# A change to a kernel

A Trainium2 kernel in raw Bass. Each change is traced through the code before it is run; then its result is given, and at the end why.

## The inputs

From the reference program:

~~~python
kernel_name = 'mk_metaformer_d2_conv_nhwc768_r2_d189d4'
~~~

The reference program's inputs, by name, type and shape:

~~~text
x: float32 [1, 32, 32, 384]
L0_conv_qkv_w: float32 [384, 1152]
L0_conv_qkv_b: float32 [1152]
L0_conv_proj_w: float32 [384, 384]
L0_conv_proj_b: float32 [384]
L0_conv_rel_pos_h: float32 [63, 32]
L0_conv_rel_pos_w: float32 [63, 32]
L0_ffn_Wr: float32 [384, 8]
L0_ffn_br: float32 [8]
L0_ffn_Wgu: float32 [8, 384, 768]
L0_ffn_bgu: float32 [8, 768]
L0_ffn_Wd: float32 [8, 384, 384]
L0_ffn_bd: float32 [8, 384]
L1_conv_w_qkv: float32 [640, 384]
L1_conv_w_out: float32 [384, 384]
L1_ffn_Wg_s: float32 [1, 384, 768]
L1_ffn_Wu_s: float32 [1, 384, 768]
L1_ffn_Wd_s: float32 [1, 768, 384]
L1_ffn_Wg_r: float32 [8, 384, 768]
L1_ffn_Wu_r: float32 [8, 384, 768]
L1_ffn_Wd_r: float32 [8, 768, 384]
L1_ffn_W_router: float32 [384, 8]
L1_ffn_expert_bias: float32 [8]
~~~

## The kernel

This version passes the check below. Parts that the changes do not touch are left out, as marked.

~~~python
from contextlib import ExitStack
import concourse.bass as bass
from concourse import mybir
F32 = mybir.dt.float32
F32R = mybir.dt.float32r
I32 = mybir.dt.int32
U32 = mybir.dt.uint32
ACT = mybir.ActivationFunctionType
ALU = mybir.AluOpType
AX = mybir.AxisListType
P = 128
GRID = 32
T = GRID * GRID
NT = T // P
C = 384
KC = C // P
D = 32
G = P // D
QK_SCALE = D ** -0.5
REL_SCALE = D ** 0.5
BANK = 512
HALF = T // BANK
WIN = 7
MASKED = -float(2 ** 100)
E = 8
# ... lines 26 to 31 left out
        self.eng, self.sem, self.n, self.off = eng, sem, 0, None
    def value(self):
        return self.n if self.off is None else self.off + self.n
    def wait(self, ins):
        self.n += 1
        ins.then_inc(self.sem, 1)
        self.eng.wait_ge(self.sem, self.value())
    def enter(self, turn, per_turn):
        self.first, self.per = self.n, per_turn
# ... lines 41 to 47 left out
        self.layer, self.I, self.slots = layer, inner, slots
        self.IC = inner // P
        self.blocks = ROUTED_BLOCKS
        self.blocks_before = layer * ROUTED_BLOCKS
def build(nc, x, qkv_w, qk_b, v_b, proj_w, proj_b, rel_both, Wr0, br0, Wgu0, bgu0, Wd0, bd0,
          w_qkv1, w_out1, Wg_s, Wu_s, Wd_s, Wg_r, Wu_r, Wd_r, Wr1, br1, out):
    ctx = ExitStack()
    base = [nc.sbuf_base + (-nc.sbuf_base) % 64]
# ... lines 56 to 65 left out
    with ctx:
        def sem(name):
            return ctx.enter_context(nc.semaphore(name))
        X = sb("X", [P, NT, C])
        lane = base[0]
        Xn = sb("Xn", [P, NT, C])
        expS = nc.alloc_sbuf_tensor_at("expS", [P, 4, 2 * BANK], F32, offset=lane)
        k_part0 = nc.alloc_sbuf_tensor_at("k_part0", [P, 2, 2, T], F32R, offset=lane)
        base[0] = lane + 4 * 4 * 2 * BANK
        XnT = sb("XnT", [P, KC, T])
        ident = sb("ident", [P, P])
        before = sb("before", [P, P])
        ones = sb("ones", [P, P])
        stats = sb("stats", [P, NT, 6])
        mv = sb("mv", [P, NT, 2])
        var_eps = sb("var_eps", [P, NT])
        std = sb("std", [P, NT])
        rstd = sb("rstd", [P, NT])
        router_w = sb("router_w", [P, 2, KC, E])
        router_b = sb("router_b", [P, 2])
        mask_const = nc.alloc_sbuf_tensor_at("mask_const", [P, T], F32, offset=base[0])
        logits_t = sb("logits_t", [P, T])
# ... lines 88 to 91 left out
        logits = sb("logits", [P, NT, E])
        top8 = sb("top8", [P, NT, 8])
        top8i = sb("top8i", [P, NT, 8], U32)
# ... lines 95 to 122 left out
        nmax = sb("nmax", [P, KC, G * NT])
        nmax_part = sb("nmax_part", [P, 2, G, NT // HALF])
        attT = XnT
        arena = base[0]
        STACK = 4 * G * T
# ... lines 128 to 135 left out
        PARTS = 4 * KC * 6 * T
        QA = [[at("QA00", [P, G, T], PARTS, F32R), at("QA01", [P, G, T], 0, F32R)]]
        KS = [[at("KS00", [P, G, T], PARTS + STACK, F32R), at("KS01", [P, G, T], STACK, F32R)]]
        QB = [[at("QB00", [P, G, T], PARTS + 2 * STACK, F32R), at("QB01", [P, G, T], 2 * STACK, F32R)]]
# ... lines 140 to 143 left out
        Wproj = [at("Wproj0", [P, KC, C], PARTS + 3 * STACK)]
# ... lines 145 to 180 left out
        base[0] = shared_base
# ... lines 182 to 186 left out
        PS = ctx.enter_context(nc.psum_tensor("PS", [P, 8, BANK], F32))
# ... lines 188 to 195 left out
        const_in = sem("const_in")
# ... lines 197 to 202 left out
        wproj_in = sem("wproj_in")
        x_biased = sem("x_biased")
# ... lines 205 to 211 left out
        var_ready = sem("var_ready")
        std_ready = sem("std_ready")
        xn_ready = sem("xn_ready")
        xT_psum = sem("xT_psum")
        xT_act = sem("xT_act")
        xT_dve = sem("xT_dve")
# ... lines 218 to 220 left out
        parts_stored = sem("parts_stored")
        k_stored = sem("k_stored")
        a_in = [sem("a_in0"), sem("a_in1")]
        b_in = [sem("b_in0"), sem("b_in1")]
# ... lines 225 to 228 left out
        max_done = sem("max_done")
# ... lines 230 to 235 stand in the diff
        added_dve = sem("added_dve")
        added_pool = sem("added_pool")
        sums_psum = sem("sums_psum")
        weighted_copied = sem("weighted_copied")
        sums_copied = sem("sums_copied")
        inverted = sem("inverted")
        normalised = sem("normalised")
        proj_psum = sem("proj_psum")
        proj_dve = sem("proj_dve")
        xs_zeroed = sem("xs_zeroed")
        zero_ready = sem("zero_ready")
        logits_psum = sem("logits_psum")
        logits_act = sem("logits_act")
        route_psum = sem("route_psum")
# ... lines 250 to 261 left out
        shared_psum = sem("shared_psum")
# ... lines 263 to 284 left out
        B_DMAS = [[16, 4, 4], [5, 5, 4]]
        W_LOAD = [16 * 4, 16 * 3]
        W_BEFORE = [0, E * W_LOAD[0]]
        PARTS_STORED = KC - 1
        K_DMAS = 2 * G
        def placed(dmas, layer, c):
            return 16 * sum(dmas[la][ch] for la in range(2) for ch in range(KC)
                            if (la, ch) <= (layer, c) and ch % 2 == c % 2)
# ... lines 293 to 304 left out
        EARLY_JOBS = [KC, KC + 1]
# ... lines 306 to 326 left out
        def rel_views(kind, lo, a, bank):
            src = PS[:, bank, 0:4 * KC * GRID].rearrange("p (r c n) -> p c r n", r=4, c=KC)
# ... lines 329 to 331 left out
        U = [len(units(0)), len(units(1))]
        PV_BEFORE = [0, KC * U[0]]
        TILES = G * NT // HALF
        BLOCKS = KC * HALF
        def pieces(hb):
            return TILES * HALF if 0 < hb < BLOCKS else TILES
# ... lines 338 to 344 stand in the diff
            return (0, T) if layer == 0 else (max(qt - 1, 0) * P, min(qt + 2, NT) * P)
        def pieces_at(hb, v):
            n, count = TILE_UNITS[hb // BLOCKS], pieces(hb)
            return range(count * v // n, count * (v + 1) // n) if v < n else range(0)
        def exp_tile(layer, c, u):
            n = (U[0] * c + u) % 3 if layer == 0 else u % 2
            return expS2[:, :, :] if n == 2 else expS[:, 2 * n:2 * n + 2, :]
# ... lines 352 to 363 stand in the diff
            return hb // HALF % KC, j // (NT // HALF), hb % HALF * (NT // HALF) + j % (NT // HALF)
        def piece_place(hb, i):
            if hb % BLOCKS == 0:
# ... lines 367 to 534 left out
        def _(pool):
# ... lines 536 to 583 left out
            for layer in range(2):
                if layer == 0:
                    pool.wait_ge(bias_in, 16 * 2)
                    pool.wait_ge(xn_ready, NT)
                    pool.tensor_tensor(X[:, :, :], X[:, :, :],
                                       p_bias[:, :].rearrange("p (a c) -> p a c", a=1).broadcast_to([P, NT, C]),
                                       ALU.add).then_inc(x_biased, 1)
                    for t in range(NT):
                        pool.wait_ge(v_copied, t + 1)
                        pool.tensor_tensor(V[:, t, :], V[:, t, :], v_bias[:, :], ALU.add).then_inc(v_biased, 1)
                if layer:
                    pool.wait_ge(job_dve, job_number(1, "k", 0))
                    for dst, src in ((KS[1][0][0:D], k_part(1, 0, False)), (KS[1][0][3 * D:P], k_part(1, 0, True))):
                        for g in range(G):
                            pool.dma_start(dst[:, g, :].bitcast(F32), src[D * g:D * g + D].bitcast(F32)).then_inc(k_in[1], 16)
# ... lines 599 to 605 stand in the diff
                        pool.wait_ge(sums_psum, hb - 1)
                    if v > 1:
                        pool.wait_ge(added_pool, adds_through(hb, v) - 1)
                    for pair in range(2):
# ... lines 610 to 612 left out
                        heads = slice(g0 % 2 * BANK, 2 * BANK)
                        acc = exp_acc[:, hb % 2, g0:2 * pair + 2, :].rearrange("p g n -> p (g n)")
                        pool.wait_ge(exp_done, 2 * (PER_HALF * hb + v) + pair + 1)
                        older = exp_tile(0, c, u - 1)[:, pair, heads] if v == 1 else acc
                        last = pool.tensor_tensor(acc, older, exp_tile(0, c, u)[:, pair, heads], ALU.add)
                    last.then_inc(added_pool, 1)
                def normalise(hb, cuts):
                    n = BANK // cuts
                    sums, weighted = norm_buffers(hb)
                    pool.wait_ge(weighted_copied, hb + 1)
                    for i in range(cuts):
                        pool.wait_ge(inverted, normalised_before(hb) + i + 1)
                        at_half = hb % HALF * BANK + i * n
                        pool.tensor_tensor(attT[:, hb // HALF % KC, at_half:at_half + n], weighted[:, i * n:(i + 1) * n],
                                           sums[:, i * n:(i + 1) * n], ALU.mult).then_inc(normalised, 1)
                for hb in range(BLOCKS * layer, BLOCKS * (layer + 1)):
# ... lines 629 to 635 stand in the diff
                pool.wait_ge(sums_psum, BLOCKS * (layer + 1))
                def load_weights(gate_up, down, dst_gu, dst_d, done):
                    for n, src in enumerate(gate_up):
                        width = 2 * m.I // len(gate_up)
                        pool.dma_start(dst_gu[:, :, n * width:(n + 1) * width],
                                       src.rearrange("(k p) n -> p k n", p=P)).then_inc(done, 16)
                    pool.dma_start(dst_d, down.rearrange("(k p) n -> p k n", p=P)).then_inc(done, 16)
                def expert(e, slot):
# ... lines 644 to 646 left out
                    if layer == 0:
                        pool.dma_start(bgu[:, slot, :], bgu0[bass.ds(e, 1)].rearrange("a n -> (a n)").partition_broadcast(P)).then_inc(w_in, 16)
# ... lines 649 to 655 stand in the diff
                    expert(q, q)
                if layer:
                    for f in range(m.IC):
# ... lines 659 to 664 left out
                for k in range(TOP):
                    for t in range(NT):
                        pool.indirect_dma_start(
                            xs[:, :], bass.IndirectOffsetOnAxis(ap=row_i[:, k, t:t + 1], axis=0),
# ... lines 669 to 675 stand in the diff
                    done = pool.value_load(end_i[layer][0:1, bass.ds(q, 1)], min_val=1, max_val=m.blocks)
                    pool.wait_ge(w_in, (q * W_LOAD[layer] + W_BEFORE[layer]))
                    pool.wait_ge(y_dve, done + m.blocks_before)
                    expert(q, q % m.slots)
                for par in range(2):
                    pool.wait_ge(y_stored[par], 16 * (layer + 1) * ((m.blocks + 1 - par) // 2))
                for t in range(NT):
                    if t >= 4 or layer:
                        pool.wait_ge(added, NT * layer + max(t - 3, 0))
                    for k in range(TOP):
                        pool.indirect_dma_start(
                            got[:, t % 4, k, :], None, ys[:, :],
# ... lines 688 to 709 stand in the diff
                if layer == 0:
                    act.wait_ge(qk_bias_in, 16)
                for n, (kind, a, b) in enumerate(jobs(layer)):
                    act.wait_ge(job_psum, JOBS[0] * layer + n + 1)
                    bank = job_bank(layer, n)
                    cols = slice(b * BANK, (b + 1) * BANK)
                    if kind == "q":
# ... lines 717 to 720 left out
                        else:
                            act.activation(q_part(1, a, False)[:, cols], PS[:, bank, :], ACT.Copy).then_inc(hi_act, 1)
                        continue
                    if kind == "k":
# ... lines 725 to 729 left out
                        else:
                            act.activation(k_part(1, a, False)[:, cols], PS[:, bank, :], ACT.Copy).then_inc(hi_act, 1)
                        continue
# ... lines 733 to 745 stand in the diff
                def unit_exp(c, unit, lo, hi, pair):
                    act.wait_ge(score_psum, unit * 2 + (2 * base + c * (2 * U[layer]) + pair + 1))
                    number = c * U[layer] + unit
                    if pair == 0 and layer:
                        act.wait_ge(pv_done, base + number - 1)
# ... lines 751 to 757 stand in the diff
                    act.activation(exp_tile(layer, c, unit)[:, pair, :].rearrange("p (b n) -> p b n", b=2)[:, :, lo:hi],
                                   PS[:, 2 * pair:2 * pair + 2, lo:hi], ACT.Exp, scale=QK_SCALE).then_inc(exp_done, 1)
# ... lines 760 to 763 left out
                def buffers_free(hb):
                    kept = 2 if layer == 0 else 1
                    if hb >= kept:
                        act.wait_ge(normalised, normalised_before(hb - kept + 1))
                def copy_weighted(hb):
                    c, half = hb // HALF % KC, hb % HALF
                    act.wait_ge(pv_done, base + U[layer] * c + U[layer] // 2 * (half + 1))
# ... lines 771 to 782 stand in the diff
                for c in range(KC):
                    for unit, (half, kt, lo, hi) in enumerate(units(layer)):
                        v = unit % per_half
# ... lines 786 to 799 stand in the diff
                def round_weights(chunks):
# ... lines 801 to 805 left out
                for half in range(HALF):
                    cols = slice(half * BANK, (half + 1) * BANK)
                    if layer:
                        if half:
                            act.wait_ge(xT_dve, 2 * (2 * layer + 2))
                        for kc in range(KC):
# ... lines 812 to 818 stand in the diff
                act.wait_ge(gap_ready, layer + 1)
                act.activation(weight[:, 1, :], gap[:, :], ACT.Exp).then_inc(exp_gap, 1)
                if layer:
                    round_weights(range(3, m.IC))
                o = m.blocks_before
                if layer:
                    for n in range(HALF * m.IC):
                        act.wait_ge(shared_psum, n + 1)
# ... lines 827 to 862 left out
                all_blocks(act, step)
# ... lines 864 to 885 stand in the diff
                if t % (NT // 2) == NT // 2 - 1:
                    st.wait(last)
            for layer in range(2):
# ... lines 889 to 896 left out
                for n, (kind, a, b) in enumerate(jobs(layer)):
                    bank = job_bank(layer, n)
                    cols = slice(b * BANK, (b + 1) * BANK)
# ... lines 900 to 911 left out
                def maxima(hb, some):
                    for i in some:
# ... lines 914 to 917 left out
                        if hb == 0:
                            src, dst = PS[:, bank:bank + 2, :], nmax[:, c, NT * g + qt:NT * g + qt + 1]
                        elif layer == 0:
                            src, dst = PS[:, bank, :], nmax_part[:, i % HALF, g, qt % (NT // HALF):qt % (NT // HALF) + 1]
                        else:
                            src, dst = PS[:, bank, 0:hi - lo], nmax[:, c, NT * g + qt:NT * g + qt + 1]
                        dve.tensor_reduce(dst, src, axis=AX.XY if hb == 0 else AX.X,
                                          op=ALU.max, negate=True).then_inc(max_done, 1)
                def merge(hb):
                    c, half = hb // HALF % KC, hb % HALF
                    dst = nmax[:, c, :].rearrange("p (g h n) -> p g h n", g=G, h=HALF)[:, :, half, :]
# ... lines 929 to 975 stand in the diff
                        cols = slice(half * BANK, (half + 1) * BANK)
                        for kc in range(KC):
                            dve.wait_ge(xn_hi_ready, KC * half + kc + 1)
# ... lines 979 to 991 stand in the diff
                for k in range(TOP):
                    last = dve.tensor_tensor(chosen[:, k],
                                             iota_e[:, :].rearrange("p (a e) -> p a e", a=1).broadcast_to([P, NT, E]),
                                             top_f[:, :, k:k + 1].broadcast_to([P, NT, E]), ALU.is_equal)
                st.wait(last)
                dve.tensor_tensor(picked[:, :, :], chosen[:, 0], chosen[:, 1], ALU.add).then_inc(picked_ready, 1)
                dve.wait_ge(exp_gap, layer + 1)
                st.wait(dve.tensor_scalar(weight[:, 0, :], weight[:, 1, :], 1.0, None, ALU.add))
                st.wait(dve.reciprocal(weight[:, 0, :], weight[:, 0, :]))
# ... lines 1001 to 1005 left out
                for r, shift in enumerate((1, 2, 4)):
                    src, dst = tile_cum[r], tile_cum[r + 1]
# ... lines 1008 to 1119 left out
        def _(pe):
            pe.wait_ge(ident_ready, 1)
            def run_jobs(layer, first, end):
                pe.wait_ge(wq_in[layer], 16)
                for n, (kind, a, b) in list(enumerate(jobs(layer)))[first:end]:
                    bank = job_bank(layer, n)
                    if layer == 0 and n >= LATE_JOBS + 2:
                        evacuated(pe, layer, n - 2)
                    elif n >= 8:
                        evacuated(pe, layer, n - 8)
                    if kind in ("q", "k"):
                        if layer == 0 and kind == "k" and (a, b) == (0, 0):
                            pe.wait_ge(wk_in, 16)
                        col = (0 if kind == "q" else C) + a * P
                        for kc in range(KC):
                            last = pe.matmul(PS[:, bank, :], Wqkv[layer][:, kc, col:col + P], XnT[:, kc, b * BANK:(b + 1) * BANK],
                                             start=kc == 0, stop=kc == KC - 1)
                    else:
                        if a == 0 and kind == "relh":
                            evacuated(pe, layer, HALF * KC - 1)
                            pe.wait_ge(rel_ready, 1)
                        for r in range(4):
                            i = 4 * a + r
                            rhs = (q32[:, :, i * GRID:(i + 1) * GRID] if kind == "relh" else
                                   q32[:, :, :].rearrange("p c (h w) -> p c h w", w=GRID)[:, :, :, i])
                            table = rel_diff[:, i] if kind == "relh" else relw_bd[:, i:i + GRID, :]
                            last = pe.matmul(PS[:, bank, r * KC * GRID:(r + 1) * KC * GRID].rearrange("p (c n) -> p c n", c=KC),
                                             table.rearrange("p j g -> p (j g)"), rhs, start=r == 0, stop=r == 3, skip_group_check=True)
# ... lines 1148 to 1173 stand in the diff
                v_col, v_width = (2 * C, C) if layer == 0 else (C + P, P)
                njobs = len(jobs(layer))
# ... lines 1176 to 1186 left out
                def max_piece(hb, i):
# ... lines 1188 to 1192 left out
                    if hb % BLOCKS == 0:
                        if i >= 3:
# ... lines 1195 to 1201 stand in the diff
                        last = pe.matmul(PS[:, bank + (k - lo) // BANK, 0:n], QA[layer][c % 2][:, g, qt * P:(qt + 1) * P],
                                         KS[layer][c % 2][:, g, k:k + n], start=True, stop=True)
                    last.then_inc(max_psum, 1)
                def maxima_rows(hb):
                    if 0 < hb < BLOCKS:
# ... lines 1207 to 1224 stand in the diff
                        g = 2 * pair + j
                        keys = KS[layer][c % 2][:, g, kt * P:(kt + 1) * P]
                        queries = slice(half * BANK + lo, half * BANK + hi)
# ... lines 1228 to 1232 left out
                def probabilities(c, u, g):
                    half, kt, lo, hi = units(layer)[u]
                    return exp_tile(layer, c, u)[:, g // 2, (g % 2) * BANK + lo:(g % 2) * BANK + hi]
                def weighted(c, u):
                    half, kt, lo, hi = units(layer)[u]
                    first, last_one = u % (U[layer] // 2) == 0, (u + 1) % (U[layer] // 2) == 0
                    pe.wait_ge(exp_done, 2 * (PV_BEFORE[layer] + U[layer] * c + u + 1))
                    if first and (layer or c or half):
                        pe.wait_ge(weighted_copied, 2 * (KC * layer + c) + half)
                    for g in range(G):
                        vcol = P * c + D * g if layer == 0 else D * g
                        last = pe.matmul(PS[D * g:D * g + D, 6, lo:hi], V[:, kt, vcol:vcol + D], probabilities(c, u, g),
                                         start=first, stop=last_one, skip_group_check=True)
                    last.then_inc(pv_done, 1)
# ... lines 1247 to 1254 stand in the diff
                    if last_one:
# ... lines 1256 to 1273 stand in the diff
                for i in range(TILES):
                    max_piece(first_block, i)
# ... lines 1276 to 1283 left out
                for c in range(KC):
                    for u in range(U[layer]):
                        half, v = u // (U[layer] // 2), u % (U[layer] // 2)
                        coming = first_block + HALF * c + half + 1
                        last_block = coming == first_block + BLOCKS
                        some = [] if last_block else list(pieces_at(coming, v))
                        per = 2 if layer == 0 else 1
                        if some and some[0] == 0 and half == 1:
                            pe.wait_ge(a_in[(c + 1) % 2], placed(A_DMAS, layer, c + 1))
# ... lines 1293 to 1297 left out
                        if v == ROWS_AT[layer] and not last_block:
                            maxima_rows(coming)
                        if after[0] < KC:
# ... lines 1301 to 1306 stand in the diff
                        elif v == 1 and (c or half):
# ... lines 1308 to 1329 stand in the diff
                    pe.matmul(PS[:, 7, 0:NT * E], before[:, :], pk, start=True, stop=True)
                    pe.matmul(PS[:, 7, NT * E:2 * NT * E], ones[:, :], pk, start=True, stop=True).then_inc(rank_psum, 1)
# ... lines 1332 to 1334 left out
                else:
                    for n in range(HALF * m.IC):
                        half, f = n // m.IC, n % m.IC
                        cols = slice(half * BANK, (half + 1) * BANK)
# ... lines 1339 to 1440 left out
~~~

## The check

Each version is built for the chip and then run in the instruction-level simulator with its race detector on. The run must end, and the outputs must be finite and agree with the reference within bounds. A version can fail by a data race, a semaphore race, a deadlock, NaN or inf, wrong values, a read of memory that it has not written, or a refusal by the build. The simulator fills memory that was never written with NaN and refuses most reads of bytes that still belong to an earlier tile. The race detector takes semaphore waits and drains, with what follows from them, as order. Queue order serves between TensorE's matmuls and transposes, except in the row-tile case below; on another engine it does not order a compute instruction's write after an earlier compute instruction's read, whatever the distance. It also counts as data races, when nothing orders them, two engines on one PSUM bank and 32-partition quadrant, reads included; two matmuls from different row tiles of one tiling mode into one bank and quadrant; and two Pool instructions in which different Q7 cores both read or both write the same 16 partitions, the cores being counted from each operand's start partition. A wait on an engine's compute instruction covers its earlier compute instructions. Most reads of SBUF or PSUM bytes last written under another tensor's name are refused, padding included.

## Change 1, to the kernel above

~~~diff
--- before.py
+++ after.py
@@ -230,6 +230,7 @@
         max_merged = sem("max_merged")
         nmax_psum = sem("nmax_psum")
         nmax_act = sem("nmax_act")
+        nmax_dve = sem("nmax_dve")
         score_psum = sem("score_psum")
         exp_done = sem("exp_done")
         pv_done = sem("pv_done")
@@ -338,7 +339,6 @@
         def max_before(hb):
             return sum(pieces(n) for n in range(hb))
         TAIL_CUTS = 4
-        SUMS_AT = [2, 0]
         TILE_UNITS = [6, 3]
         ROWS_AT = [6, 3]
         def keys_of(layer, qt):
@@ -352,12 +352,29 @@
         def norm_buffers(hb):
             return (sum_exp2, weighted_exp2) if hb < BLOCKS and hb % 2 else (sum_exp, weighted_exp)
         PER_HALF = U[0] // HALF
+        POOL_ALL = 4
+        DIRECT = 2
         def adds_of(hb):
-            return PER_HALF - 1 if hb < BLOCKS - 1 else PER_HALF - 2
+            return PER_HALF - 1 if hb < BLOCKS - 1 else PER_HALF - 1 - DIRECT
         def adds_through(hb, v):
             return sum(adds_of(n) for n in range(hb)) + min(max(v, 1), adds_of(hb))
-        def dve_heads(hb):
-            return 1 if hb < BLOCKS - 1 else 2
+        def dve_adds_through(hb, v):
+            skipped = lambda n: POOL_ALL if n < BLOCKS - 1 else 0
+            return (sum(adds_of(n) - skipped(n) for n in range(hb))
+                    + max(min(max(v, 1), adds_of(hb)) - skipped(hb), 0))
+        def dve_heads(hb, v):
+            if hb == BLOCKS - 1:
+                return 2
+            return 0 if v <= POOL_ALL else 1
+        PROJ_V = [{5: (0, 1), 6: (2, 3)}, {3: (0, 1), 4: (2, 3)}]
+        RESIDUAL_V = [{6: (0, 1), 7: (2, 3)}, {4: (0, 1)}]
+        RECIP_V = [6, 4]
+        RECIP_V_LAST = [2, 1]
+        NORM_V_LAST = 3
+        ROUTE_BANK = [6, 1]
+        PROJ_BANK = [4, 5, 4, 5, 0, 1, 2, 3]
+        def xt_bank(n, half, kc):
+            return ([4, 5, 6], [7, 0, 1])[half][kc] if n % 2 else 3 * half + kc
         def normalised_before(hb):
             return (BLOCKS - 1 + TAIL_CUTS) * (hb // BLOCKS) + hb % BLOCKS
         def tile_of(hb, j):
@@ -599,7 +616,7 @@
                 def accumulate(hb, v):
                     if v == 0 or v > adds_of(hb):
                         return
-                    c, u, first = hb // HALF, hb % HALF * PER_HALF + v, dve_heads(hb)
+                    c, u, first = hb // HALF, hb % HALF * PER_HALF + v, dve_heads(hb, v)
                     if v == 1 and hb == 0:
                         pool.wait_ge(parts_stored, 16 * PARTS_STORED)
                     if v == 1 and hb >= 2:
@@ -629,7 +646,9 @@
                     if layer == 0:
                         for v in range(PER_HALF):
                             accumulate(hb, v)
-                    if hb > BLOCKS * layer:
+                            if hb == BLOCKS - 1 and v == NORM_V_LAST:
+                                normalise(hb - 1, 1)
+                    if hb > BLOCKS * layer and hb != BLOCKS - 1:
                         normalise(hb - 1, 1)
                 normalise(BLOCKS * (layer + 1) - 1, TAIL_CUTS)
                 m = moes[layer]
@@ -649,7 +668,7 @@
                         pool.dma_start(bd[:, slot, :], bd0[bass.ds(e, 1)].rearrange("a n -> (a n)").partition_broadcast(P)).then_inc(w_in, 16)
                 if layer:
                     load_weights([Wg_s, Wu_s], Wd_s, shared_gu[:, :, :], shared_d[:, :, :], shared_in)
-                early = 1 if layer else m.slots
+                early = 1 if layer else m.slots - 1
                 for q in range(early):
                     if q:
                         pool.wait_ge(w_in, W_BEFORE[layer] + q * W_LOAD[layer])
@@ -669,7 +688,8 @@
                             Xn[:, t, :], None).then_inc(scattered, 16)
                 for q in range(early, m.slots):
                     pool.wait_ge(w_in, W_BEFORE[layer] + q * W_LOAD[layer])
-                    pool.wait_ge(shared_psum, HALF * m.IC)
+                    if layer:
+                        pool.wait_ge(shared_psum, HALF * m.IC)
                     expert(q, q)
                 pool.wait_ge(tables_ready, layer + 1)
                 with pool.Fori(m.slots, E) as q:
@@ -688,22 +708,23 @@
                             bass.IndirectOffsetOnAxis(ap=row_i[:, k, t:t + 1], axis=0)).then_inc(got_in[t % 4], 16)
         @block.scalar
         def _(act):
+            def root(n, half):
+                act.wait_ge(var_ready, 2 * n + half + 1)
+                tiles = slice(NT // 2 * half, NT // 2 * (half + 1))
+                act.activation(std[:, tiles], var_eps[:, tiles], ACT.Sqrt).then_inc(std_ready, 1)
             def ln_and_transposes(n):
-                def root(half):
-                    act.wait_ge(var_ready, 2 * n + half + 1)
-                    tiles = slice(NT // 2 * half, NT // 2 * (half + 1))
-                    act.activation(std[:, tiles], var_eps[:, tiles], ACT.Sqrt).then_inc(std_ready, 1)
                 def copy(half, kc):
                     act.wait_ge(xT_psum, 6 * n + 3 * half + kc + 1)
-                    act.activation(XnT[:, kc, half * BANK:(half + 1) * BANK], PS[:, 3 * half + kc, :],
+                    act.activation(XnT[:, kc, half * BANK:(half + 1) * BANK], PS[:, xt_bank(n, half, kc), :],
                                    ACT.Copy).then_inc(xT_act, 1)
-                root(0)
-                if n % 2:
-                    root(1)
+                if n % 2 == 0:
+                    root(n, 0)
+                else:
+                    root(n, 1)
                 for kc in range(KC):
                     copy(0, kc)
                 if n % 2 == 0:
-                    root(1)
+                    root(n, 1)
                 copy(1, 0)
             for layer in range(2):
                 ln_and_transposes(2 * layer)
@@ -733,13 +754,12 @@
                     dst, src = rel_views(kind, False, a, bank)
                     act.activation(dst, src, ACT.Copy).then_inc(hi_act, 1)
                 base = PV_BEFORE[layer]
-                def copy_rows(c, half, pair):
+                def copy_rows(c, half):
                     hb = BLOCKS * layer + HALF * c + half
-                    if pair == 0:
-                        act.wait_ge(nmax_psum, hb + 1)
-                        act.wait_ge(b_in[c % 2], placed(B_DMAS, layer, c))
+                    act.wait_ge(nmax_psum, 2 * hb + 1)
+                    act.wait_ge(b_in[c % 2], placed(B_DMAS, layer, c))
                     rows = 1 if layer == 0 else D
-                    for g in (2 * pair, 2 * pair + 1):
+                    for g in range(2):
                         last = act.activation(QB[layer][c % 2][D:D + rows, g, half * BANK:(half + 1) * BANK],
                                               PS[D * g:D * g + rows, 4, :], ACT.Copy)
                     last.then_inc(nmax_act, 1)
@@ -751,7 +771,7 @@
                     elif pair == 0 and number >= 3:
                         hb, v = divmod(number - 3, PER_HALF)
                         act.wait_ge(pv_done, number - 2)
-                        act.wait_ge(added_dve, adds_through(hb, v))
+                        act.wait_ge(added_dve, dve_adds_through(hb, v))
                         act.wait_ge(added_pool, adds_through(hb, v))
                     elif pair == 0 and number == 2:
                         act.wait_ge(parts_stored, 16 * PARTS_STORED)
@@ -771,12 +791,11 @@
                     buffers_free(hb)
                     act.activation(norm_buffers(hb)[1][:, :], PS[:, 6, :], ACT.Copy).then_inc(weighted_copied, 1)
                 def copy_sums(hb):
-                    act.wait_ge(sums_psum, hb + 1)
+                    act.wait_ge(pv_done, base + U[layer] * (hb // HALF % KC) + U[layer] // 2 * (hb % HALF + 1))
                     buffers_free(hb)
                     act.activation(norm_buffers(hb)[0][:, :], PS[:, 7, :], ACT.Copy).then_inc(sums_copied, 1)
                 act.activation(warm[:, :], ones[:, 0:1], ACT.Exp)
-                copy_rows(0, 0, 0)
-                copy_rows(0, 0, 1)
+                copy_rows(0, 0)
                 if layer == 0:
                     act.wait_ge(k_stored, 16 * 2)
                 per_half = U[layer] // HALF
@@ -786,14 +805,16 @@
                         next_rows = v == per_half - 1 and HALF * c + half + 1 < BLOCKS
                         for pair in range(2):
                             unit_exp(c, unit, lo, hi, pair)
-                            if next_rows:
-                                copy_rows(c + half, 1 - half, pair)
+                            if next_rows and pair == 0:
+                                copy_rows(c + half, 1 - half)
                         hb = BLOCKS * layer + HALF * c + half
                         if v == 0 and (c or half):
                             copy_weighted(hb - 1)
-                        if v == SUMS_AT[layer] and (c or half):
+                        if layer and v == 0 and (c or half):
                             copy_sums(hb - 1)
-                copy_sums(BLOCKS * (layer + 1) - 1)
+                root(2 * layer + 1, 0)
+                if layer:
+                    copy_sums(BLOCKS * (layer + 1) - 1)
                 copy_weighted(BLOCKS * (layer + 1) - 1)
                 m = moes[layer]
                 ln_and_transposes(2 * layer + 1)
@@ -812,7 +833,7 @@
                             act.wait_ge(xT_act, 4 * (2 * layer + 1) + 3 + half)
                             act.activation(xn_hi[:, kc, cols], XnT[:, kc, cols], ACT.Copy).then_inc(xn_hi_ready, 1)
                     act.wait_ge(logits_psum, 2 * layer + half + 1)
-                    act.activation(logits_t[0:E, cols], PS[0:E, 6 + half, :], ACT.Identity,
+                    act.activation(logits_t[0:E, cols], PS[0:E, 2 + half, :], ACT.Identity,
                                    bias=router_b[0:E, layer:layer + 1]).then_inc(logits_act, 1)
                 if layer:
                     round_weights(range(1, 3))
@@ -864,22 +885,28 @@
         @block.vector
         def _(dve):
             st = Steps(dve, dve_step)
-            def normalise(n, half, eps):
+            def variances(n, half, eps):
                 tiles = range(NT // 2 * half, NT // 2 * (half + 1))
                 ts = slice(tiles[0], tiles[-1] + 1)
                 for t in tiles:
                     last = dve.bn_aggr(mv[:, t, :], stats[:, t, :])
                 st.wait(last)
                 dve.tensor_scalar(var_eps[:, ts], mv[:, ts, 1], eps, None, ALU.add).then_inc(var_ready, 1)
+            def scaled(n, half):
+                tiles = range(NT // 2 * half, NT // 2 * (half + 1))
+                ts = slice(tiles[0], tiles[-1] + 1)
                 dve.wait_ge(std_ready, 2 * n + half + 1)
                 st.wait(dve.reciprocal(rstd[:, ts], std[:, ts]))
                 for t in tiles:
                     dve.tensor_scalar(Xn[:, t, :], X[:, t, :], mv[:, t, 0:1], rstd[:, t:t + 1],
                                       ALU.subtract, ALU.mult).then_inc(xn_ready, 1)
+            def normalise(n, half, eps):
+                variances(n, half, eps)
+                scaled(n, half)
             def copy_transposes(n):
                 for kc in (1, 2):
                     dve.wait_ge(xT_psum, 6 * n + 3 + kc + 1)
-                    dve.tensor_copy(XnT[:, kc, BANK:2 * BANK], PS[:, 3 + kc, :]).then_inc(xT_dve, 1)
+                    dve.tensor_copy(XnT[:, kc, BANK:2 * BANK], PS[:, xt_bank(n, 1, kc), :]).then_inc(xT_dve, 1)
             def statistics(t, sem, count):
                 dve.wait_ge(sem, count)
                 last = dve.bn_stats(stats[:, t, :], X[:, t, :])
@@ -929,47 +956,75 @@
                     dve.wait_ge(max_done, max_before(hb + 1))
                     dve.tensor_tensor(dst, nmax_part[:, 0], nmax_part[:, 1], ALU.min).then_inc(max_merged, 1)
                 def reciprocals(hb, cuts):
-                    dve.wait_ge(sums_copied, hb + 1)
                     n, sums = BANK // cuts, norm_buffers(hb)[0]
+                    if layer == 0:
+                        dve.wait_ge(sums_psum, hb + 1)
+                        if hb >= 2:
+                            dve.wait_ge(normalised, normalised_before(hb - 1))
+                    else:
+                        dve.wait_ge(sums_copied, hb - BLOCKS + 1)
                     for i in range(cuts):
-                        dve.reciprocal(sums[:, i * n:(i + 1) * n], sums[:, i * n:(i + 1) * n]).then_inc(inverted, 1)
+                        src = PS[:, 7, i * n:(i + 1) * n] if layer == 0 else sums[:, i * n:(i + 1) * n]
+                        dve.reciprocal(sums[:, i * n:(i + 1) * n], src).then_inc(inverted, 1)
                 def accumulate(hb, v):
-                    if v == 0 or v > adds_of(hb):
+                    heads = dve_heads(hb, v)
+                    if v == 0 or v > adds_of(hb) or heads == 0:
                         return
                     c, u = hb // HALF, hb % HALF * PER_HALF + v
-                    heads = dve_heads(hb)
                     acc = exp_acc[:, hb % 2, 0:heads, :].rearrange("p g n -> p (g n)")
                     dve.wait_ge(exp_done, 2 * (PER_HALF * hb + v) + 1)
-                    if v == 1 and hb == 0:
-                        dve.wait_ge(parts_stored, 16 * PARTS_STORED)
-                    if v == 1 and hb >= 2:
+                    if v == 1:
                         dve.wait_ge(sums_psum, hb - 1)
-                    if v > 1:
-                        dve.wait_ge(added_dve, adds_through(hb, v) - 1)
+                    elif dve_heads(hb, v - 1) == 0:
+                        dve.wait_ge(added_pool, adds_through(hb, v - 1))
+                    else:
+                        dve.wait_ge(added_dve, dve_adds_through(hb, v) - 1)
                     older = exp_tile(0, c, u - 1)[:, 0, 0:heads * BANK] if v == 1 else acc
                     dve.tensor_tensor(acc, older, exp_tile(0, c, u)[:, 0, 0:heads * BANK], ALU.add).then_inc(added_dve, 1)
+                def copy_rows(hb):
+                    c = hb // HALF % KC
+                    dve.wait_ge(nmax_psum, 2 * hb + 2)
+                    dve.wait_ge(b_in[c % 2], placed(B_DMAS, layer, c))
+                    rows = 1 if layer == 0 else D
+                    for g in range(2, G):
+                        last = dve.tensor_copy(QB[layer][c % 2][D:D + rows, g, hb % HALF * BANK:(hb % HALF + 1) * BANK],
+                                               PS[D * g:D * g + rows, 4, :])
+                    last.then_inc(nmax_dve, 1)
+                def residual(t):
+                    dve.wait_ge(proj_psum, NT * layer + t + 1)
+                    if layer == 0:
+                        dve.wait_ge(x_biased, 1)
+                    dve.tensor_tensor(X[:, t, :], X[:, t, :], PS[:, PROJ_BANK[t], 0:C], ALU.add).then_inc(proj_dve, 1)
+                    statistics(t, proj_dve, NT * layer + t + 1)
                 first_block, end_block = BLOCKS * layer, BLOCKS * (layer + 1)
                 maxima(first_block, range(TILES))
+                copy_rows(first_block)
                 for hb in range(first_block, end_block):
+                    last = hb == end_block - 1
                     for v in range(U[layer] // HALF):
                         if layer == 0:
                             accumulate(hb, v)
-                        if hb + 1 < end_block:
+                        if not last:
                             maxima(hb + 1, pieces_at(hb + 1, v))
                             if layer == 0 and v == TILE_UNITS[0] - 1:
                                 merge(hb + 1)
-                        if v == ROWS_AT[layer] and hb > first_block:
+                            if v == ROWS_AT[layer]:
+                                copy_rows(hb + 1)
+                        if v == (RECIP_V_LAST if last else RECIP_V)[layer] and hb > first_block:
                             reciprocals(hb - 1, 1)
+                        if last:
+                            for t in RESIDUAL_V[layer].get(v, ()):
+                                residual(t)
+                if layer:
+                    for t in (2, 3):
+                        residual(t)
+                variances(2 * layer + 1, 0, 1e-5)
                 reciprocals(end_block - 1, TAIL_CUTS)
+                scaled(2 * layer + 1, 0)
+                for t in range(NT // HALF, NT):
+                    residual(t)
+                normalise(2 * layer + 1, 1, 1e-5)
                 m = moes[layer]
-                for t in range(NT):
-                    dve.wait_ge(proj_psum, NT * layer + t + 1)
-                    if layer == 0:
-                        dve.wait_ge(x_biased, 1)
-                    dve.tensor_tensor(X[:, t, :], X[:, t, :], PS[:, t, 0:C], ALU.add).then_inc(proj_dve, 1)
-                    statistics(t, proj_dve, NT * layer + t + 1)
-                    if t % (NT // 2) == NT // 2 - 1:
-                        normalise(2 * layer + 1, t // (NT // 2), 1e-5)
                 copy_transposes(2 * layer + 1)
                 if layer:
                     for half in range(HALF):
@@ -979,13 +1034,15 @@
                             dve.tensor_tensor(xn_lo[kc][:, cols], XnT[:, kc, cols], xn_hi[:, kc, cols].bitcast(F32),
                                               ALU.subtract).then_inc(xn_lo_ready, 1)
                 dve.wait_ge(pool_const, 1)
-                dve.wait_ge(route_psum, layer + 1)
-                st.wait(dve.tensor_copy(logits[:, :, :], PS[:, 6, 0:NT * E].rearrange("p (t e) -> p t e", e=E)))
-                for t in range(NT):
-                    last = dve.max(top8[:, t, :], logits[:, t, :])
-                st.wait(last)
-                for t in range(NT):
-                    last = dve.max_index(top8i[:, t, :], top8[:, t, :], logits[:, t, :])
+                for half in range(HALF):
+                    ts = slice(NT // HALF * half, NT // HALF * (half + 1))
+                    dve.wait_ge(route_psum, HALF * layer + half + 1)
+                    st.wait(dve.tensor_copy(logits[:, ts, :], PS[:, ROUTE_BANK[half], ts.start * E:ts.stop * E].rearrange("p (t e) -> p t e", e=E)))
+                    for t in range(ts.start, ts.stop):
+                        last = dve.max(top8[:, t, :], logits[:, t, :])
+                    st.wait(last)
+                    for t in range(ts.start, ts.stop):
+                        last = dve.max_index(top8i[:, t, :], top8[:, t, :], logits[:, t, :])
                 st.wait(last)
                 dve.tensor_tensor(gap[:, :], top8[:, :, 1], top8[:, :, 0], ALU.subtract).then_inc(gap_ready, 1)
                 st.wait(dve.tensor_copy(top_f[:, :, :], top8i[:, :, 0:2]))
@@ -1148,26 +1205,36 @@
                     last.then_inc(job_psum, 1)
             def transposes(n):
                 layer = n // 2
-                for half in range(HALF):
-                    if n % 2:
-                        pe.wait_ge(proj_dve, NT * layer + 3 * (half + 1))
+                def transpose(half):
                     for kc in range(KC):
                         for t in range(4 * half, 4 * half + 4):
                             pe.wait_ge(xn_ready, NT * n + t + 1)
-                            last = pe.transpose(PS[:, 3 * half + kc, (t % 4) * P:(t % 4 + 1) * P], Xn[:, t, kc * P:(kc + 1) * P], ident[:, :])
+                            last = pe.transpose(PS[:, xt_bank(n, half, kc), (t % 4) * P:(t % 4 + 1) * P], Xn[:, t, kc * P:(kc + 1) * P], ident[:, :])
                         last.then_inc(xT_psum, 1)
+                def copied(half):
                     pe.wait_ge(xT_act, 4 * n + 3 + half)
                     if half:
                         pe.wait_ge(xT_dve, 2 * (n + 1))
-                    if n % 2:
-                        pe.wait_ge(const_in, 16 * 4)
-                        pe.wait_ge(proj_dve, NT * layer + 7 + half)
-                        for kc in range(KC):
-                            last = pe.matmul(PS[0:E, 6 + half, :], router_w[:, layer, kc, :], XnT[:, kc, half * BANK:(half + 1) * BANK],
-                                             start=kc == 0, stop=kc == KC - 1)
-                        last.then_inc(logits_psum, 1)
-                    elif half == 0:
-                        run_jobs(layer, 0, EARLY_JOBS[layer])
+                if n % 2 == 0:
+                    transpose(0)
+                    copied(0)
+                    run_jobs(layer, 0, EARLY_JOBS[layer])
+                    transpose(1)
+                    copied(1)
+                    return
+                pe.wait_ge(normalised, normalised_before(BLOCKS * layer) + BLOCKS - 1 + TAIL_CUTS)
+                transpose(0)
+                pe.wait_ge(inverted, normalised_before(BLOCKS * layer) + BLOCKS - 1 + TAIL_CUTS)
+                pe.wait_ge(proj_dve, NT * layer + 6)
+                transpose(1)
+                for half in range(HALF):
+                    copied(half)
+                    pe.wait_ge(const_in, 16 * 4)
+                    pe.wait_ge(proj_dve, NT * layer + 7 + half)
+                    for kc in range(KC):
+                        last = pe.matmul(PS[0:E, 2 + half, :], router_w[:, layer, kc, :], XnT[:, kc, half * BANK:(half + 1) * BANK],
+                                         start=kc == 0, stop=kc == KC - 1)
+                    last.then_inc(logits_psum, 1)
             for layer in range(2):
                 transposes(2 * layer)
                 run_jobs(layer, EARLY_JOBS[layer], JOBS[layer])
@@ -1195,7 +1262,8 @@
                             pe.wait_ge(max_done, number - 2)
                     else:
                         if i == 0:
-                            pe.wait_ge(nmax_act, 2 * hb)
+                            pe.wait_ge(nmax_act, hb)
+                            pe.wait_ge(nmax_dve, hb)
                         pe.wait_ge(max_done, number if i == 0 else number - 1)
                     for k in range(lo, hi, BANK):
                         n = min(k + BANK, hi) - k
@@ -1207,18 +1275,19 @@
                         pe.wait_ge(max_merged, hb)
                     else:
                         pe.wait_ge(max_done, max_before(hb + 1))
-                    for n in range(NT // HALF):
-                        for g in range(G):
-                            c, column = hb // HALF % KC, NT * g + hb % HALF * (NT // HALF) + n
-                            last = pe.matmul(PS[D * g:D * g + D, 4, n * P:(n + 1) * P],
-                                             nmax[:, c, column:column + 1].broadcast_to([P, D]), ident[:, :],
-                                             start=n == 0, stop=n == NT // HALF - 1, skip_group_check=True)
-                    last.then_inc(nmax_psum, 1)
+                    for pair in range(2):
+                        for n in range(NT // HALF):
+                            for g in (2 * pair, 2 * pair + 1):
+                                c, column = hb // HALF % KC, NT * g + hb % HALF * (NT // HALF) + n
+                                last = pe.matmul(PS[D * g:D * g + D, 4, n * P:(n + 1) * P],
+                                                 nmax[:, c, column:column + 1].broadcast_to([P, D]), ident[:, :],
+                                                 start=n == 0, stop=n == NT // HALF - 1, skip_group_check=True)
+                        last.then_inc(nmax_psum, 1)
                 def scores(c, u, pair):
                     half, kt, lo, hi = units(layer)[u]
                     use = 2 * (PV_BEFORE[layer] + U[layer] * c + u) + pair
                     if u % (U[layer] // 2) == 0:
-                        pe.wait_ge(nmax_act, 2 * (BLOCKS * layer + HALF * c + half) + pair + 1)
+                        pe.wait_ge(nmax_dve if pair else nmax_act, BLOCKS * layer + HALF * c + half + 1)
                     if use >= 2:
                         pe.wait_ge(exp_done, use - 1)
                     for j in range(2):
@@ -1247,8 +1316,8 @@
                 def sums(c, u):
                     half, kt, lo, hi = units(layer)[u]
                     first, last_one = u % (U[layer] // 2) == 0, (u + 1) % (U[layer] // 2) == 0
-                    if first:
-                        pe.wait_ge(sums_copied, 2 * (KC * layer + c) + half)
+                    if first and (c or half):
+                        pe.wait_ge(sums_copied, HALF * c + half)
                     for g in range(G):
                         last = pe.matmul(PS[D * g:D * g + D, 7, lo:hi], ones[:, 0:D], probabilities(c, u, g),
                                          start=first, stop=last_one, skip_group_check=True)
@@ -1256,18 +1325,33 @@
                         last.then_inc(sums_psum, 1)
                 def totals(hb):
                     end = hb == BLOCKS - 1
-                    pe.wait_ge(added_dve, adds_through(hb, PER_HALF))
+                    pe.wait_ge(added_dve, dve_adds_through(hb, PER_HALF))
                     pe.wait_ge(added_pool, adds_through(hb, PER_HALF))
                     if hb:
-                        pe.wait_ge(sums_copied, hb)
+                        pe.wait_ge(inverted, hb)
                     for g in range(G):
                         last = pe.matmul(PS[D * g:D * g + D, 7, :], ones[:, 0:D], exp_acc[:, hb % 2, g, :],
                                          start=True, stop=not end, skip_group_check=True)
+                    if not end:
+                        last.then_inc(sums_psum, 1)
+                def direct_sums(u, end):
+                    pe.wait_ge(exp_done, 2 * (PV_BEFORE[0] + U[0] * (KC - 1) + u + 1))
+                    for g in range(G):
+                        last = pe.matmul(PS[D * g:D * g + D, 7, :], ones[:, 0:D], probabilities(KC - 1, u, g),
+                                         start=False, stop=end, skip_group_check=True)
                     if end:
-                        for g in range(G):
-                            last = pe.matmul(PS[D * g:D * g + D, 7, :], ones[:, 0:D], probabilities(KC - 1, U[0] - 1, g),
-                                             start=False, stop=True, skip_group_check=True)
-                    last.then_inc(sums_psum, 1)
+                        last.then_inc(sums_psum, 1)
+                def project(t):
+                    pe.wait_ge(normalised, normalised_before(BLOCKS * layer)
+                               + (BLOCKS - 1 if t < NT // HALF else BLOCKS + t - NT // HALF))
+                    if t == 0:
+                        pe.wait_ge(wproj_in, 16 * (layer + 1))
+                    if t in (2, 3):
+                        pe.wait_ge(proj_dve, NT * layer + t - 1)
+                    for kc in range(KC):
+                        last = pe.matmul(PS[:, PROJ_BANK[t], 0:C], attT[:, kc, t * P:(t + 1) * P], Wproj[layer][:, kc, :],
+                                         start=kc == 0, stop=kc == KC - 1)
+                    last.then_inc(proj_psum, 1)
                 pe.wait_ge(a_in[0], placed(A_DMAS, layer, 0))
                 pe.wait_ge(k_in[layer], 16 * K_DMAS)
                 first_block = BLOCKS * layer
@@ -1301,6 +1385,11 @@
                             scores(*after, 1)
                         for i in some[per:2 * per]:
                             max_piece(coming, i)
+                        direct = layer == 0 and last_block and v >= PER_HALF - DIRECT
+                        if direct:
+                            if v == PER_HALF - DIRECT:
+                                totals(BLOCKS - 1)
+                            direct_sums(u, v == PER_HALF - 1)
                         weighted(c, u)
                         if layer:
                             sums(c, u)
@@ -1308,22 +1397,20 @@
                             totals(HALF * c + half - 1)
                         for i in some[2 * per:]:
                             max_piece(coming, i)
-                if layer == 0:
-                    totals(BLOCKS - 1)
-                for t in range(NT):
-                    pe.wait_ge(normalised, (BLOCKS - 1 + TAIL_CUTS) * layer + (BLOCKS - 1 if t < NT // HALF else BLOCKS + t - NT // HALF))
-                    if t == 0:
-                        pe.wait_ge(wproj_in, 16 * (layer + 1))
-                    for kc in range(KC):
-                        last = pe.matmul(PS[:, t, 0:C], attT[:, kc, t * P:(t + 1) * P], Wproj[layer][:, kc, :],
-                                         start=kc == 0, stop=kc == KC - 1)
-                    last.then_inc(proj_psum, 1)
+                        if last_block:
+                            for t in PROJ_V[layer].get(v, ()):
+                                project(t)
+                for t in range(NT // HALF, NT):
+                    project(t)
                 m = moes[layer]
                 transposes(2 * layer + 1)
-                pe.wait_ge(logits_act, 2 * (layer + 1))
-                for t in range(NT):
-                    last = pe.transpose(PS[:, 6, t * E:(t + 1) * E], logits_t[0:E, t * P:(t + 1) * P], ident[0:E, 0:E])
-                last.then_inc(route_psum, 1)
+                for half in range(HALF):
+                    pe.wait_ge(logits_act, 2 * layer + half + 1)
+                    if half:
+                        pe.wait_ge(xT_act, 4 * (2 * layer + 1) + 4)
+                    for t in range(NT // HALF * half, NT // HALF * (half + 1)):
+                        last = pe.transpose(PS[:, ROUTE_BANK[half], t * E:(t + 1) * E], logits_t[0:E, t * P:(t + 1) * P], ident[0:E, 0:E])
+                    last.then_inc(route_psum, 1)
                 def ranks():
                     pe.wait_ge(picked_ready, layer + 1)
                     pk = picked[:, :, :].rearrange("p t e -> p (t e)")
~~~

### Trace

Step 1. Hunks in order.
- `nmax_dve` is a new semaphore; `SUMS_AT` goes.
- Helpers: `POOL_ALL = 4`, `DIRECT = 2`, `dve_adds_through`, per-unit `dve_heads`, the `*_V` tables, `ROUTE_BANK`, `PROJ_BANK`, `xt_bank`.
- Pool: `accumulate` uses `dve_heads(hb, v)`; `normalise(4)` moves to v = 3 of block 5; one early expert fewer in layer 0; the `shared_psum` wait only in layer 1.
- ACT: `root` hoisted; `copy_rows` keeps g = 0, 1 and signals `nmax_act` once; `copy_sums` only in layer 1, on `pv_done` instead of `sums_psum`; logits read from banks 2, 3.
- DVE: `normalise` split; reciprocals of layer 0 read bank 7; `copy_rows` for g = 2, 3; some residuals moved into the last block; routing in halves.
- PE: odd transposes use banks 4, 5, 6 and 7, 0, 1; rows signal per pair; `sums` waits renumbered; `totals`, `direct_sums`, `project`; routes in banks 6 and 1.

Step 2. Row copies. PE increments `nmax_psum` twice a block: block hb leaves 2hb+1 after quadrants 0, 1 of bank 4, and 2hb+2 after quadrants 2, 3. ACT waits `2 * hb + 1`, DVE `2 * hb + 2`. While ACT reads quadrants 0, 1, PE may write 2, 3. Is that a bank conflict? The Trainium skill's PSUM page makes the conflict one of bank and quadrant, so these are disjoint. The next writer of the bank waits `nmax_act >= hb` and `nmax_dve >= hb`; block 1 needs 1 of each, and both come from block 0. `scores` waits for the copier of its own pair. DVE's new operand is one PSUM input and an SBUF output, which is legal for that engine.

Step 3. Head sums, layer 0. With 8 units a half (taken from the tables), `adds_of` is 7 for blocks 0 to 4 and 5 for block 5. DVE skips v = 1..4, so it does 3 adds in those blocks; at v = 5 it waits `added_pool` through v = 4, which covers Pool's write of head 0. Then v = 6 waits for its own earlier add. In block 5 DVE takes two heads for v = 1..5. `dve_adds_through(5, 8)` is 15 + 5 = 20, matching 3·5 + 5 increments. ACT's reuse wait uses the same count together with Pool's. The counts agree.

Step 4. Totals of block 5. `totals(BLOCKS - 1)` runs at v = 6 with `stop=not end`, then `direct_sums` adds u = 14 and 15 with `start=False`. The accumulated v = 0..5 plus 6, 7 make all eight. The last `sums_psum` now precedes `weighted(2, 15)`. Can DVE's `scaled(1, 0)` then overwrite Xn, which shares bytes with `expS`, while PE still reads? The tile for c = 2, u = 15 is (32 + 15) % 3 = 2, so `expS2`, which is not `expS`. The u = 14 tile is in `expS`, but `weighted(2, 14)` is issued before `direct_sums(15)`, so the semaphore covers it. This overlap closes.

Step 5. Bank 7 in layer 0. DVE's `reciprocals` waits `sums_psum >= hb + 1` and reads the bank; `totals(hb)` waits `inverted >= hb`, one increment for each block up to 4. No copy remains in layer 0, so `sums_copied` starts at 0 in layer 1; DVE's `hb - BLOCKS + 1` and PE's `HALF * c + half` agree with that.

Step 6. Bank 7 in layer 1, where ACT still copies. The new wait is
`act.wait_ge(pv_done, base + U[layer] * (hb // HALF % KC) + U[layer] // 2 * (hb % HALF + 1))`.
Does `pv_done` cover the matmuls that write bank 7? PE's order is
`weighted(c, u)` / `if layer:` / `sums(c, u)`.
`weighted` ends with `last.then_inc(pv_done, 1)`; the `sums` matmuls come after it and signal only `sums_psum`. Take block 6 (c = 0, half 0) with U[1] = 10, as five key tiles a half suggest. The wait is base + 5, met by `weighted(0, 4)`. The four matmuls of `sums(0, 4)` into `PS[D * g:D * g + D, 7, lo:hi]` are issued after that, so the wait says nothing of them. ACT reads `PS[:, 7, :]`, all quadrants of the same bank.

Step 7. Does something else order that read? ACT reaches `copy_sums(6)` at half 1, v = 0, after `unit_exp` of unit 5, which waits `score_psum`. PE issues `scores(*after, 1)` ahead of `weighted(c, u)`; the printed `after` branch stands before it, and the two-pair exp ring allows that unit 5 is scored before `sums(0, 4)`. `unit_exp`'s own wait is `pv_done >= base + number - 1` = base + 4, lower still. `copy_weighted(6)` waits the same base + 5. `buffers_free(6)` waits for layer 0's `normalised`. None follows `sums(0, 4)`. The removed `sums_psum` wait was the one that did.

Step 8. The same for the other blocks: `copy_sums` for blocks 7 to 10 has the same shape. The last, block 11, is different: `root(3, 0)` waits `var_ready`, behind residuals 2 and 3, hence behind `project(3)`, which PE issues after `sums` of the last unit. That one is ordered. So five of six copies are exposed, whatever the real value of U[1].

Step 9. Remaining places. Odd transposes into 4, 5: `xn_ready` follows residuals 2 and 3 on DVE. Bank 6: total `normalised` implies `weighted_copied`. Bank 7: total `inverted`. Banks 0, 1: `proj_dve >= NT * layer + 6`. Logits in 2, 3: `NT * layer + 7 + half`. Route bank 1: `copied(1)` waited `xT_dve`. Whether layer 1's shared matmuls touch bank 1 before DVE reads the route lies in lines left out. `project(2)` waits for `proj_dve` of residual 0, which DVE issues at the same unit; no cycle shows.

Step 10. No deadlock, wrong count or illegal operand was met in layer 0. The forecast is a data race in layer 1: ACT's copy of bank 7 against PE's `sums` matmuls of the block's last unit, a conflict of one bank and the same quadrants that nothing orders. The detector works from waits, so it should be reported on every schedule, ahead of any wrong sums.

Verdict before the run: it fails with a data race (chance of passing: 4 in 100).

### Result

The version failed with a data race.

~~~text
PsumBankConflict: PSUM bank conflict (core 0): Activation READ(PS) and the earlier PE WRITE(PS) both use PSUM bank 7, partitions 0-31, and nothing orders them: the earlier instruction is PE instruction #1674 and engine Activation is only synchronized with PE instructions through #1673.
Prior Instruction I-7580 :  PE Matmult out=[dt.float32@PS_set+3968:[[4096, 32], [1, 128]]] in=[dt.float32@expS_51_set+384:[[4096, 128], [1, 128]], dt.float32@ones_56_set:[[128, 128], [1, 32]]] start_tensor_calc=False stop_tensor_calc=True tile_size=(128, 32) tile_position=(0, 0) 
Current Instruction I-2022 : ACT Activation wait:S[normalised]>=9 out=[dt.float32@sum_exp_106_set:[[512, 128], [1, 512]]] in=[dt.float32@PS_set+3584:[[4096, 128], [1, 512]], 0, 1, 0] func=ActivationFunctionType.Copy  update:S[sums_copied]++1
~~~

## Trying a fix

Steps 6 and 7 found this. The `normalised` wait of 9 marks block 6. PE instruction #1674, which writes bank 7, is a `sums` matmul of its last unit; Activation is ordered only through #1673, where `pv_done` ends `weighted`. A repair must make `copy_sums` wait on `sums_psum`.

~~~diff
--- before.py
+++ after.py
@@ -792,5 +792,5 @@
                     act.activation(norm_buffers(hb)[1][:, :], PS[:, 6, :], ACT.Copy).then_inc(weighted_copied, 1)
                 def copy_sums(hb):
-                    act.wait_ge(pv_done, base + U[layer] * (hb // HALF % KC) + U[layer] // 2 * (hb % HALF + 1))
+                    act.wait_ge(sums_psum, hb + 1)
                     buffers_free(hb)
                     act.activation(norm_buffers(hb)[0][:, :], PS[:, 7, :], ACT.Copy).then_inc(sums_copied, 1)
~~~

Layer 0 leaves `sums_psum` at 6: five from `totals`, one from `direct_sums`. Each layer 1 block adds one after its last `sums`, so `hb + 1` covers exactly the block being copied. No cycle shows: PE issues `sums(0, 4)` without needing `sums_copied` of that block, and ACT has already finished unit 5. The remaining risk is a fault hidden later in layer 1, chiefly route bank 1 or logits banks 2 and 3 against the shared matmuls, whose lines are left out. Chance of passing: 77 in 100.

The patched version failed with a data race.

~~~text
PsumBankConflict: PSUM bank conflict (core 0): DVE READ(PS) and the earlier PE WRITE(PS) both use PSUM bank 1, partitions 0-31, and nothing orders them: the earlier instruction is PE instruction #2277 and engine DVE is only synchronized with PE instructions through #2259. Two engines may not access one 2048-byte PSUM bank within the same 32-partition quadrant at the same time, reads included and whether or not their bytes overlap (here partitions 0-127 on PE and 0-127 on DVE): the bank is one single-ported RAM per partition and the hardware does not arbitrate. On trn2 the NEFF runs to completion and NRT reports TRAINIUM_NC_ERROR_TYPE_PSUM_COLLISION (NRT_EXEC_COMPLETED_WITH_ERR, code 1004), a colliding read can return corrupted data and a colliding Activation or DVE write is mostly dropped; measured for every pairing of a PE write, an Activation read or write and a DVE read or write in one block, clean across quadrants and across banks. Order the two with a semaphore wait, or put them on different banks. (neuron-cc's scheduler fences such pairs, in a pass concourse does not run; Tile 
~~~

### A second try, on top of the first

The first fault is gone: the message has moved from bank 7 to bank 1, a second fault that the first hid and step 9 left open. DVE reads bank 1 while ordered only through PE #2259; PE #2277 writes it later. Of the printed bank 1 reads, residual 5 is covered by `proj_dve`, the transpose copy by `xT_dve`. The route copy of half 1 is not: after `route_psum` nothing printed holds PE back, so the writer is likely a layer 1 shared matmul. `ROUTE_BANK = [6, 1]` set it off; all routes were in bank 6. The halves need two banks that PE leaves alone until DVE has read them. Bank 7 fits: its `xT_act` wait already stands before the half 1 transposes, and `ranks` waits `picked_ready`. A wait before the shared matmuls would shorten their overlap with routing.

~~~diff
--- before.py
+++ after.py
@@ -372,5 +372,5 @@
         RECIP_V_LAST = [2, 1]
         NORM_V_LAST = 3
-        ROUTE_BANK = [6, 1]
+        ROUTE_BANK = [6, 7]
         PROJ_BANK = [4, 5, 4, 5, 0, 1, 2, 3]
         def xt_bank(n, half, kc):
~~~

DVE's second route copy moves off bank 1, and `picked_ready` follows both copies, so `ranks` cannot overwrite bank 7 early. Counts and waits stay as they are, so no new deadlock arises. The risk is that a left-out shared matmul uses bank 7 before `ranks`; this is unlikely, since that bank also has to hold the rank results for DVE. A further hidden fault late in layer 1 stays possible. Chance of passing: 83 in 100.

The patched version passed the check.

The pass confirms both repairs: the run of the first try lacked only the bank move and failed. The patch cures both faults, not run on a chip; it gives up `copy_sums`'s earlier start and the second route's place in bank 1. The first try's "must make `copy_sums` wait on `sums_psum`" is too strict: PE could also issue `sums` ahead of `weighted`, with the `exp_done` wait of `weighted` moved ahead of both, so that `pv_done` covers both. The second fault could also be mended by a wait for DVE's copy before the PE write of bank 1. "PE #2277 writes it later" holds against #2259 only: the message calls it "the earlier PE WRITE". That a shared matmul writes it, and that none uses bank 7, rested on left-out lines.

## Why change 1 failed

Before the change `copy_sums` waited for `sums_psum`, which the last matmul of `sums` increments.

Second fault: one 32-partition quadrant of a bank may be written by one engine and read by another only when the writer is ordered after the last read, or the reader after the write. `route_psum` orders DVE's copy after the transposes, and holds back no later PE write. Before the change the routes stayed in bank 6. The second run puts the unordered write 18 PE instructions past what DVE had waited for; moving the half 1 route alone cleared it, so the read was that copy. The writer is likely a shared matmul of layer 1, in lines left out. In bank 7 the printed next writer, `ranks`, waits for `picked_ready`, which DVE increments after both copies.

The rule on bank and quadrant is the checker's and the Trainium skill's PSUM page's. That page reports `PSUM_COLLISION` and wrong reads on trn2, and the copy of sums could also miss the last unit's sum, so a chip would be harmed if the accesses overlapped (not run).

The trace in hindsight. The forecast was right for the first fault. Steps 6 and 7 decided it, and they hold. In step 8 the five exposed copies are those of blocks 6 to 10.

Step 6 took U[1] = 10 from "as five key tiles a half suggest"; the final range of columns 384 to 511 fits that. Step 7 leaned on the left-out `after` lines; the first message settles it.

Step 9 raised the second fault as a doubt about bank 1 and the shared matmuls, and step 10 did not carry it into the forecast. The second run bears out that the route read in bank 1 was unordered against a PE write; that the writer is a shared matmul stays likely, not shown. The patched version puts the second route in bank 7.

To carry over. When a wait on one matmul group's semaphore is swapped for another group's, read the producer's issue order: a wait covers only instructions up to the one that increments, not matmuls issued after it into the bank being read. When a result moves to another bank, look for the next writer of that bank and for what makes it wait.
